# A change to a kernel

A Trainium2 kernel in raw Bass for eight cores. Each change is traced through the code before it is run; then its result is given, and at the end why.

## The inputs

From the reference program:

~~~python
kernel_name = 'mk_metaformer_d2_conv_nchw128_8f74b1'
~~~

The reference program's inputs, by name, type and shape, before any split over the cores:

~~~text
x: float32 [16, 128, 28, 28]
L0_conv_W: float32 [128, 128, 3, 3]
L0_ffn_sigma: float32 [16]
L0_ffn_phi: float32 [4096, 16]
L0_ffn_M_u: float32 [4, 3, 128, 128]
L0_ffn_M_phi_plus: float32 [4, 16, 128, 128]
L0_ffn_M_phi_minus: float32 [4, 16, 128, 128]
L0_ffn_log_weights: float32 [4]
L0_ffn_gumbel: float32 [4]
L1_conv_weights: float32 [128, 128, 3, 3]
L1_conv_bias: float32 [128]
L1_ffn_gate_w: float32 [64, 128]
L1_ffn_gate_b: float32 [64]
L1_ffn_weight1: float32 [64, 129, 512]
L1_ffn_weight2: float32 [64, 513, 128]
~~~

## The kernel

This version passes the check below. Parts that the changes do not touch are left out, as marked.

~~~python
from contextlib import ExitStack
import concourse.bass as bass
from concourse import mybir
F32 = mybir.dt.float32
BF16 = mybir.dt.bfloat16
ALU = mybir.AluOpType
ACT = mybir.ActivationFunctionType
AX_X = mybir.AxisListType.X
CORES = 8
IMAGES = 16
B, C, H, W = IMAGES // CORES, 128, 28, 28
T = H * W
# ... lines 13 to 22 left out
GROUPS = 4
# ... lines 24 to 37 left out
QUAD = 4
CHUNK_QUADS = (13, 12, 12, 12, 13, 12, 12, 12)
CHUNKS = len(CHUNK_QUADS)
ROW_GROUPS = (0, 1, 2, 3), (4, 5), (6,), (7,)
FMAX = QUAD * max(CHUNK_QUADS)
YB = 4
UC = 2 * 3 * B * 2 * QUAD
YR = 2 * B * 2 * QUAD
E, HID, O = 64, 512, 128
HC = HID // 128
TT, NT = 112, T // 112
EG = E // GROUPS
TE = 4
TSTEPS = EG // TE
W2_EARLY = 3
W2_LOADS = 2
W1_STEP = 2
W1_LOADS = EG // W1_STEP
W1_PARTS = (EG * (TSTEPS - 1) // TSTEPS, EG // TSTEPS)
def chunk_start(n):
    return QUAD * sum(CHUNK_QUADS[:n])
# ... lines 59 to 108 left out
    on = {(t.j, t.tap, g) for tiles in DISTANCE_STEPS[:PIECE_STEPS] for g, t in enumerate(tiles) if t.on_act}
# ... lines 110 to 208 left out
        over = m.sb("over", [128, PER_GROUP, TAPS, GROUPS])
# ... lines 210 to 238 left out
        combined, cut = m.sems("combined cut")
# ... lines 240 to 524 left out
def spectral_forward(nc, dram, const, gates, sp_, mat, mat_in, tab, tab_out, x, fp, parts_stored):
    PAD = N_LAG - 1
    wts, hard, sig = gates["wts"], gates["hard"], gates["sig"]
    with ExitStack() as ctx:
# ... lines 529 to 550 left out
        def bank(k, p, ri):
            src = fwd[k][2 * p + ri][:, 0:NF].rearrange("c (q f) -> c q f", f=QUAD)
            return src[:, :, :, None].to_broadcast([128, NF // QUAD, QUAD, 2 if p == 0 else 1])
# ... lines 554 to 678 left out
def banks_of(n):
    nq = CHUNK_QUADS[n]
    return [(y, min(GROUPS, nq - GROUPS * y)) for y in range(-(-nq // GROUPS))]
def store_rows(eng, dram, yc, n, y, quads, y_out):
    for f in range(QUAD):
        if quads == 1:
            own = yc[RG * f + f:RG * (f + 1):QUAD, y, 0:C]
        else:
            own = yc[f:RG * quads:QUAD, y, f * C:(f + 1) * C]
        eng.dma_start(dram["yt"][n, y, f, 0:YR // QUAD * quads], own).then_inc(y_out, 16)
def load_rows(eng, dram, ys, n, y_in):
# ... lines 690 to 692 left out
    for r in range(2):
        first = r * QUAD * nq
        eng.dma_start(ys[first:first + GROUPS * QUAD * full, n], rows[r, 0:GROUPS * QUAD * full]).then_inc(y_in, 16)
        if nq % GROUPS:
            first += GROUPS * QUAD * full
            eng.dma_start(ys[first:first + QUAD, n], rows[r, GROUPS * QUAD * full::GROUPS]).then_inc(y_in, 16)
def spectral_apply(nc, dram, sp_, mat, mat_in, tab, tab_out, gf1, ys, yc_last, idft, rows_in, late_out, idft_in):
# ... lines 700 to 703 left out
    with ExitStack() as ctx:
        m = Mem(nc, ctx, "bm")
        gf = [m.sb("gf0", [128, 2 * FMAX, C])[:], gf1]
        uc = m.sb("uc", [128, 2, FMAX // QUAD, UC])
# ... lines 708 to 716 left out
        def pieces(n):
            out = []
            for y, quads in banks_of(n):
# ... lines 720 to 733 left out
        def gather_rows(eng, group):
            for n in ROW_GROUPS[group]:
                for y, _ in banks_of(n):
                    eng.wait_ge(y_out[y], 16 * QUAD * (uses(n, y) + 1))
                load_rows(eng, dram, ys, n, rows_in[group])
        @block.sync
        def _(sp):
# ... lines 741 to 744 left out
            for n in range(CHUNKS - 1):
# ... lines 746 to 748 left out
                for y, quads in banks_of(n):
                    sp.wait_ge(y_dve if y % 2 else y_act, copies(n, y))
                    store_rows(sp, dram, yc, n, y, quads, y_out[y] if n < CHUNKS - 2 else late_out)
# ... lines 752 to 764 left out
        def _(pe):
            def make(s, q):
                n, odd = divmod(s, 2)
                nf, f0 = QUAD * CHUNK_QUADS[n], chunk_start(n)
# ... lines 769 to 778 left out
            def apply(s, y, quads, ri, columns):
                n, odd = divmod(s, 2)
                nf = QUAD * CHUNK_QUADS[n]
                table = uc[:, n % 2].rearrange("c q (t s) -> c q t s", t=2)
                matrices = by_column(odd, nf)
                first, last = columns.start == 0, quads == 1 or columns.stop == 512
# ... lines 785 to 794 left out
                for g in range(GROUPS):
                    quad = GROUPS * y + (0 if quads == 1 else g)
                    f = ri * nf + QUAD * quad
                    own = slice(f + g, f + g + 1) if quads == 1 else slice(f, f + QUAD)
                    wide = own.stop - own.start
                    mm = pe.matmul(yp[RG * g:RG * (g + 1), y, columns], table[:, quad, ri, YR // 2 * odd:YR // 2 * odd + YR],
                                   matrices[:, columns.start // wide:columns.stop // wide, own],
                                   start=(odd == 0 and ri == 0), stop=(odd == 1 and ri == 1 and last))
                if ri == 1 and last:
                    if (y, quads) == banks_of(n)[-1]:
# ... lines 805 to 809 left out
            for s in range(SETS):
                for q in range(NQ):
                    if s + 1 < SETS:
                        make(s + 1, q)
                    for *piece, steps in pieces(s // 2):
                        if steps == q + 1:
                            apply(s, *piece)
        def take(eng, copy, mine, g_taken, y_taken):
            def matrices(s, q):
                n, odd = divmod(s, 2)
                nf = QUAD * CHUNK_QUADS[n]
                if q == mine:
                    if s == 1:
                        eng.wait_ge(tab_out, 16 * (CHUNKS - 2))
                        eng.wait_ge(uc_copied, 2)
                    if s >= 2:
                        eng.wait_ge(applied, s - 1)
                eng.wait_ge(g_made, s * NQ + q + 1)
                out = by_column(odd, nf)[:, q * EQ:(q + 1) * EQ]
                copy(out, gp[:, q % GB, 0:EQ * 2 * nf].rearrange("p (e f) -> p e f", e=EQ)).then_inc(g_taken, 1)
            def results(n, y, quads):
                last = n == CHUNKS - 1
                if last:
                    eng.wait_ge(g_made, (SETS - 1) * NQ)
                elif uses(n, y):
                    eng.wait_ge(y_out[y], 16 * QUAD * uses(n, y))
                banks = banks_of(n)
                if (y, quads) == banks[-1]:
                    eng.wait_ge(applied, 2 * n + 2)
                else:
                    eng.wait_ge(y_made, sum(len(banks_of(i)) - 1 for i in range(n)) + y + 1)
                wide = 1 if quads == 1 else QUAD
                to, of = (t[:, y, 0:wide * C] for t in (yc_last if last else yc, yp))
                copy(to.rearrange("p (f e) -> p f e", f=wide), of.rearrange("p (e f) -> p f e", f=wide)).then_inc(y_taken, 1)
            for q in range(mine, NQ, 2):
                matrices(0, q)
            for s in range(SETS):
                n, odd = divmod(s, 2)
                mine_left = [(y, quads) for y, quads in banks_of(n) if odd and y % 2 == mine]
                for q in range(mine, NQ, 2):
                    if s + 1 < SETS:
                        matrices(s + 1, q)
                    if mine_left and q >= max(p[4] for p in pieces(n) if p[0] == mine_left[0][0]):
                        results(n, *mine_left.pop(0))
                for y, quads in mine_left:
                    results(n, y, quads)
        @block.scalar
        def _(act):
            take(act, lambda o, i: act.activation(o, i, ACT.Copy), 0, g_act, y_act)
        @block.vector
        def _(dve):
            take(dve, dve.tensor_copy, 1, g_dve, y_dve)
def load_experts(eng, dram, w1, w1_in, loads, first=0):
    for i in loads:
        to, of = ((i - n) * W1_STEP for n in (first, 0))
        eng.dma_start(w1[:, to:to + W1_STEP], dram["w1"][:, of:of + W1_STEP]).then_inc(w1_in[i], 16)
def inverse_and_conv(nc, dram, const, mask, x, ys, yc_last, idft, part, rows_in, late_out, idft_in, room, gate, gate_in,
                     w1a, w1b, w1_in, w2a, w2_in):
    with ExitStack() as ctx:
        m = Mem(nc, ctx, "cc")
        xpad = m.sb("xpad", [128, B, HP, WP])
        w = m.sb("w", [128, TAPS, C])
        bias = m.sb("bias", [128, 1])
        inv = m.banks("inv", 2 * B)
        norm = Norm(nc, ctx, "cn", const, 0, m.banks("stat", QUARTERS), quarter(x), frame_inner(xpad), room)
        acc = inv
        inv_ok, masked, last_out, restored, conv_ok, w_in, framed = m.sems("inv_ok masked last_out restored conv_ok w_in framed")
        last = CHUNKS - 1
        block = ctx.enter_context(nc.Block())
        def loads(n):
            return 2 * (1 + (CHUNK_QUADS[n] % GROUPS > 0))
        @block.sync
        def _(sp):
            sp.wait_ge(late_out, 16 * QUAD * len(banks_of(last - 1)))
            load_rows(sp, dram, ys, last - 1, rows_in[2])
            for y, quads in banks_of(last):
                store_rows(sp, dram, yc_last, last, y, quads, last_out)
            sp.wait_ge(last_out, 16 * QUAD * len(banks_of(last)))
            load_rows(sp, dram, ys, last, rows_in[3])
            sp.dma_start(w[:], dram["w_conv"]).then_inc(w_in, 16)
# ... lines 890 to 896 stand in the diff
            for i in range(W2_LOADS):
                sp.dma_start(w2a[:, i], dram["w2"][:, i]).then_inc(w2_in[i], 16)
        @block.gpsimd
        def _(pool):
            pool.memset(xpad[:, :, 0:HP:HP - 1, :], 0.0).then_inc(framed, 1)
            pool.memset(xpad[:, :, 1:H + 1, 0:WP:WP - 1], 0.0).then_inc(framed, 1)
        @block.tensor
        def _(pe):
            def back(k, p, n):
                used = 2 * QUAD * CHUNK_QUADS[n]
                return pe.matmul(inv[2 * k + p][:, 0:HALF], ys[0:used, n, B * p + k], idft[0:used, n, p],
                                 start=(n == 0), stop=(n == last))
            for group, chunks in enumerate(ROW_GROUPS):
                pe.wait_ge(rows_in[group], 16 * sum(loads(n) for n in chunks))
                for n in chunks:
                    pe.wait_ge(idft_in[n // (CHUNKS // 2)], 16)
                    for k in range(B):
                        for p in range(2):
                            mm = back(k, p, n)
                            if n == last:
                                mm.then_inc(inv_ok, 1)
            norm.pe_means(pe, [(restored, 2 * b + 2) for b in range(B)])
            norm.pe_variances(pe)
            norm.pe_spreads(pe)
            pe.wait_ge(w_in, 32)
            pe.wait_ge(framed, 2)
            for q in range(QUARTERS):
                b, h = divmod(q, 2)
                pe.wait_ge(norm.normed, 2 * b + 2)
                for tap in range(TAPS):
                    dy, dx = divmod(tap, 3)
                    r0 = h * ROWS + dy
                    mm = pe.matmul(acc[q][:, 0:HALF], w[:, tap], xpad[:, b, r0:r0 + ROWS, dx:dx + W],
                                   start=(tap == 0), stop=(tap == TAPS - 1))
# ... lines 931 to 936 stand in the diff
        def _(dve):
            for k in range(B):
                for p in range(2):
                    dve.wait_ge(inv_ok, 2 * k + p + 1)
                    dve.tensor_tensor(part[:, 2 * k + p], inv[2 * k + p][:, 0:HALF], mask[:, p:T:2], ALU.mult).then_inc(masked, 1)
                for p in range(2):
                    dve.wait_ge(masked, 2 * k + p + 1)
                    dve.tensor_tensor(x[:, k, p:T:2], x[:, k, p:T:2], part[:, 2 * k + p], ALU.add).then_inc(restored, 1)
            norm.dve_centre(dve)
            norm.dve_invert(dve)
            norm.dve_scale(dve)
            dve.wait_ge(w_in, 32)
            for q in range(QUARTERS):
                dve.wait_ge(conv_ok, q + 1)
                dve.scalar_tensor_tensor(quarter(x)(q), acc[q][:, 0:HALF], bias[:, 0:1], quarter(x)(q), ALU.add, ALU.add)
def layer1_route(nc, dram, const, x, probs, px, room, gate, gate_in, w2b, w2_in):
    with ExitStack() as ctx:
        m = Mem(nc, ctx, "cr")
        z = m.sb("z", [128, B, T])
        zt = m.sb("zt", [TT, B, NT, C])
        col = m.sb("col", [128, 4])
        top = m.sb("top", [128, 8])
        carry = m.sb("carry", [128, 2])
        turned = m.psum("turned", 4)
        lgp = m.banks("lgp", 2)
        sum_p = m.banks("sum", 1)[0]
        gw, gb = gate
        norm = Norm(nc, ctx, "ctn", const, 1, [turned[:, q] for q in range(QUARTERS)], quarter(x), lambda q: grid(quarter(z)(q)), room)
        lg, rest = (norm.sq.rearrange("p q t -> p (q t)")[:, i * T:(i + 1) * T] for i in range(2))
        pt = z[0:TT].rearrange("p b t -> p (b t)")[:, 0:NT * B * E].rearrange("p (i e) -> p i e", i=NT)
        logits_ok, biased, neg_ok, exp_ok, step, kept = m.sems("logits_ok biased neg_ok exp_ok step kept")
        turn_ok, turn_taken, summed, px_zero = m.sems("turn_ok turn_taken summed px_zero")
        pr = probs
        block = ctx.enter_context(nc.Block())
        @block.sync
        def _(sp):
            for i in range(2):
                if i == 1:
                    sp.wait_ge(norm.spread, QUARTERS)
                sp.dma_start(w2b[i], dram["w2"][:, W2_LOADS, :, i]).then_inc(w2_in[W2_LOADS + i], 16)
        @block.gpsimd
        def _(pool):
            pool.wait_ge(kept, 1)
            pool.memset(px[:], 0.0).then_inc(px_zero, 1)
        @block.tensor
        def _(pe):
            norm.pe_means(pe)
            norm.pe_variances(pe)
            norm.pe_spreads(pe)
            pe.wait_ge(gate_in, 32)
            pe.wait_ge(norm.normed, QUARTERS)
            for h in range(2):
                for k in range(B):
                    mm = pe.matmul(lgp[h][E * k:E * (k + 1), 0:HALF], gw, z[:, k, cols(h)], start=True, stop=True)
                mm.then_inc(logits_ok, 1)
            def turn(banks, source):
                for i in range(NT):
                    mm = pe.transpose(turned[0:TT, banks + i // 4, (i % 4) * C:(i % 4 + 1) * C], source[:, i * TT:(i + 1) * TT],
                                      const["ident"][:])
                mm.then_inc(turn_ok, 1)
            for k in range(B):
                turn(2 * k, z[:, k])
            hold_clock(pe, const, sum_p, HOLD_MAX)
            pe.wait_ge(kept, 1)
            pe.wait_ge(turn_taken, 1)
            turn(0, pr[:])
            hold_clock(pe, const, sum_p, HOLD_TURN)
            pe.wait_ge(turn_taken, 3)
            for k in range(B):
                for i in range(NT):
                    mm = pe.matmul(sum_p[:, E * k:E * (k + 1)], zt[:, k, i], pt[:, i, E * k:E * (k + 1)],
                                   start=(i == 0), stop=(i == NT - 1))
            mm.then_inc(summed, 1)
        @block.scalar
        def _(act):
            norm.act_squares(act)
            norm.act_roots(act)
            act.wait_ge(gate_in, 32)
            for h in range(2):
                act.wait_ge(logits_ok, h + 1)
# ... lines 1017 to 1054 left out
def layer1_experts(nc, dram, const, px, w1a, w1b, w1_in, w2a, w2b, w2_in, probs, x):
# ... lines 1056 to 1059 left out
    with ExitStack() as ctx:
# ... lines 1061 to 1077 left out
        later = w1a[:].rearrange("p e g h -> p (e g h)").rearrange("p (i g c n) -> p i g c n", g=GROUPS, c=HALF_C, n=TE * O)
        def w2(load, i):
# ... lines 1080 to 1084 left out
            return later[:, place, :, i], w1_in[place + (load == LOADS - 1 and i == 1)], 32
# ... lines 1086 to 1090 left out
        def _(sp):
            sp.dma_start(b1[:], dram["b1"]).then_inc(b1_in, 16)
            sp.dma_start(b2[:], dram["b2"]).then_inc(b2_in, 16)
            for load in range(W2_EARLY, LOADS):
                if load < LOADS - 1:
                    sp.wait_ge(w1_used, load - W2_EARLY + 1)
                    sp.dma_start(later[:, load - W2_EARLY], dram["w2"][:, load]).then_inc(w1_in[load - W2_EARLY], 16)
                else:
                    for i in range(HALF_C):
                        sp.wait_ge(w1_used, load - W2_EARLY + 1 + i)
                        sp.dma_start(later[:, load - W2_EARLY, :, i], dram["w2"][:, load, :, i]).then_inc(w1_in[load - W2_EARLY + i], 16)
# ... lines 1102 to 1112 left out
        def _(pe):
# ... lines 1114 to 1130 left out
            for e in range(EG):
                if e % W1_STEP == 0:
                    pe.wait_ge(w1_in[e // W1_STEP], 16)
                if e == TURN_AT:
                    turn(0)
                w1, at = (w1a, e) if e < W1_PARTS[0] else (w1b, e - W1_PARTS[0])
# ... lines 1137 to 1139 left out
                if e % W1_STEP == W1_STEP - 1:
# ... lines 1141 to 1172 left out
        def _(dve):
            dve.wait_ge(b1_in, 16)
            for half in range(2):
                dve.wait_ge(w1_used, (half + 1) * EG // 2 // W1_STEP)
# ... lines 1177 to 1188 left out
def build(nc, dram):
    with ExitStack() as ctx:
# ... lines 1191 to 1195 left out
        parts_stored, late_out = m.sems("parts_stored late_out")
# ... lines 1197 to 1199 left out
        w1_in = [m.sem(f"w1_in{i}") for i in range(W1_LOADS)]
# ... lines 1201 to 1209 left out
        sizes = (CHUNKS * 2 * B * C, B * T, len(banks_of(CHUNKS - 1)) * 512)
# ... lines 1211 to 1215 left out
        with ExitStack() as hats_ctx:
# ... lines 1217 to 1219 left out
            tab = gf1.rearrange("p f e -> p (f e)")[:, 0:NF // QUAD * UC].rearrange("p (q c) -> p q c", c=UC)
# ... lines 1221 to 1223 left out
            spectral_apply(nc, dram, sp_, mat, mat_in, tab, tab_out, gf1, ys, yc_last, idft, rows_in, late_out, idft_in)
        w1a = m.sb("w1a", [128, W1_PARTS[0], GROUPS, HID], side="right")
        w1b = odd.rearrange("p (e g h) -> p e g h", e=W1_PARTS[1], g=GROUPS)
# ... lines 1227 to 1231 left out
        inverse_and_conv(nc, dram, const, mask, x, ys, yc_last, idft, part, rows_in, late_out, idft_in, room, gate, gate_in,
                         w1a, w1b, w1_in, w2a, w2_in)
# ... lines 1234 to 1237 left out
        layer1_experts(nc, dram, const, px, w1a, w1b, w1_in, w2a, w2b, w2_in, probs, x)
def _transform_tables(np):
# ... lines 1240 to 1246 left out
    for n, nq in enumerate(CHUNK_QUADS):
        for i in range(nq):
            y, g = divmod(i, GROUPS)
            groups = min(GROUPS, max(CHUNK_QUADS) - GROUPS * y)
            for r, part in enumerate((re, im)):
                for k in range(QUAD):
                    row = r * QUAD * nq + GROUPS * QUAD * y + groups * k + g
                    inv[row, n] = part[:, chunk_start(n) + QUAD * i + k].reshape(HALF, 2).T * (2.0 / T)
# ... lines 1255 to 1285 left out
SCRATCH = {"utab": (CHUNKS, C, FMAX // QUAD, UC), "yt": (CHUNKS, YB, QUAD, YR // QUAD * GROUPS, C)}
PARTS = {"mat_parts": (SLOTS, K_F, 3, 2, MP), "hat_parts": (128, 3, NF)}
def kernel(**inputs):
# ... lines 1289 to 1293 left out
    dram = {k: nc.dram_tensor(f"in_{k}", a.shape, F32, kind="ExternalInput").ap() for k, a in shared.items()}
    dram["x"] = nc.dram_tensor("in_x", images[0].shape, F32, kind="ExternalInput").ap()
    dram |= {k: nc.dram_tensor(f"scratch_{k}", shape, F32).ap() for k, shape in SCRATCH.items()}
    dram |= {k: nc.dram_tensor(f"scratch_{k}", shape, BF16).ap() for k, shape in PARTS.items()}
    dram["out"] = nc.dram_tensor("out", (C, B, T), F32, kind="ExternalOutput").ap()
# ... lines 1299 to 1303 left out
~~~

## The check

Each version is built for the chip and then run in the instruction-level simulator with its race detector on. The run must end, and the outputs must be finite and agree with the reference within bounds. A version can fail by a data race, a semaphore race, a deadlock, NaN or inf, wrong values, a read of memory that it has not written, or a refusal by the build. The simulator fills memory that was never written with NaN and refuses most reads of bytes that still belong to an earlier tile. The race detector takes semaphore waits and drains, with what follows from them, as order. Queue order serves between TensorE's matmuls and transposes, except in the row-tile case below; on another engine it does not order a compute instruction's write after an earlier compute instruction's read, whatever the distance. It also counts as data races, when nothing orders them, two engines on one PSUM bank and 32-partition quadrant, reads included; two matmuls from different row tiles of one tiling mode into one bank and quadrant; and two Pool instructions in which different Q7 cores both read or both write the same 16 partitions, the cores being counted from each operand's start partition. A wait on an engine's compute instruction covers its earlier compute instructions. Most reads of SBUF or PSUM bytes last written under another tensor's name are refused, padding included.

## Change 1, to the kernel above

~~~diff
--- before.py
+++ after.py
@@ -890,7 +890,6 @@
             sp.dma_start(bias[:], dram["b_conv"]).then_inc(w_in, 16)
             for dst, name in zip(gate, ("gate_w", "gate_b")):
                 sp.dma_start(dst, dram[name]).then_inc(gate_in, 16)
-            load_experts(sp, dram, w1a, w1_in, range(W1_PARTS[0] // W1_STEP))
             sp.wait_ge(inv_ok, 2 * B)
             load_experts(sp, dram, w1b, w1_in, range(W1_PARTS[0] // W1_STEP, W1_LOADS), W1_PARTS[0] // W1_STEP)
             sp.wait_ge(restored, 2 * B)
@@ -931,6 +930,7 @@
                 mm.then_inc(conv_ok, 1)
         @block.scalar
         def _(act):
+            load_experts(act, dram, w1a, w1_in, range(W1_PARTS[0] // W1_STEP))
             norm.act_squares(act)
             norm.act_roots(act)
         @block.vector
~~~

### Trace

1. Hunk 1, at 890: the SP queue loses `load_experts(sp, dram, w1a, w1_in, range(W1_PARTS[0] // W1_STEP))`. It stood after the bias and gate loads and before `sp.wait_ge(inv_ok, 2 * B)`. Hunk 2, at 931: the ACT queue gains the same call as its first work in the block. Touched: `w1a`, `w1_in[0..5]`, `dram["w1"]`.

2. Counts. `EG` = 64/4 = 16 and `TSTEPS` = 4, so `W1_PARTS` = (12, 4). `range(12 // 2)` gives loads 0 to 5. The first trip writes `w1a[:, 0:2]`, the middle one (3) `w1a[:, 6:8]` and the last (5) `w1a[:, 10:12]`, which is the end of the buffer. Each adds 16 to its own semaphore. Loads 6 and 7 stay on SP and go to `w1b` with `first=6`, so their targets are 0:2 and 2:4. No load is lost or doubled.

3. Is the ACT queue legal for these copies? They are plain F32 DRAM-to-SBUF copies. The Trainium skill says that DMAs issued from ACT are hardware-generated like those from SP and run on the same 16 engines. `pe.wait_ge(w1_in[e // W1_STEP], 16)` still meets one full increment before the first reuse. That closes legality and the semaphore counts.

4. Which waits preceded the call on SP? `sp.wait_ge(late_out, 16 * QUAD * len(banks_of(last - 1)))` and `sp.wait_ge(last_out, ...)`. Chunk 6 has 12 quads, hence 3 banks, and the first threshold is 16·4·3 = 192. Chunk 7 likewise gives 192 on `last_out`. The new call on ACT has neither wait in front of it.

5. What does `late_out` protect? In `spectral_apply`, SP runs `store_rows(sp, dram, yc, n, y, quads, y_out[y] if n < CHUNKS - 2 else late_out)`. For n = 6 the twelve DMAs read `yc` and signal only `late_out`. `results` for n = 7 writes `yc_last`, so no reuse of `yc` forces those stores to finish there. The call passes `late_out` into `inverse_and_conv`, where it is first waited for in the printed lines. SP can therefore leave the spectral block with reads of `yc` in flight.

6. Does the block boundary order them? A boundary lines up engine streams, but these SP stores are not known to be complete from it; the Trainium skill says that only the full increment means the data has landed. SP observes `late_out` at 192 inside the new block, and nothing carries that observation to ACT before its first instruction.

7. Are `yc` and `w1a` in shared bytes? `yc` is not an argument of `spectral_apply`, while `yc_last` and `gf1` are, so `yc` belongs to the function's own scope, freed on return. Its allocation, in 708 to 716, is left out. `w1a` is allocated after that return, on the right side: 12·4·512·4 = 98,304 bytes per partition if F32, as the DRAM inputs are.

8. How likely is the overlap? The local scope holds `gf0`, 104·128·4 = 53,248 bytes, and `uc`, 2·13·96·4 = 9,984, plus `yc` and possibly a matrix buffer of similar size. The persistent left tensors stand below. With about 208 KiB usable, `w1a` reaches down to roughly 110 KiB. `yc`, above 62 KiB of local tensors and the persistent ones, plausibly lies inside it. Exact addresses rest on omitted lines.

9. Could another tensor be exposed? `gf0`, `uc` and the matrix buffers are read by engine instructions whose consumers have finished by the boundary. `yc_last` is stored in this block while `part`, `ys` and `yc_last` outlive the allocation of `w1a`, so those bytes are separate. Only `yc` has outstanding reads.

10. ACT's neighbours: `norm.act_squares(act)` follows six issues and reads nothing of `w1a`, so it is only delayed. SP's remaining `w1b` load keeps its `inv_ok` wait, so the buffers under `odd` keep their guard.

11. Weighing: the semaphores, shapes and queue are sound. The riskiest access is the first `w1a` write from ACT against the chunk 6 stores still reading `yc`; the removed order was SP's `late_out` wait. Values may well survive, but the detector needs the missing order only. The forecast is a data race, with the remaining doubt in the unseen placement of `yc`.

Verdict before the run: it fails with a data race (chance of passing: 27 in 100).

### Result

The version failed with a data race.

~~~text
RaceCondition: Single-core race (core 0)
WRITE(k_w1a) without proper synchronization with prior op READ(bm_yc) that updates k_late_out to 16, but this WRITE only waited on k_late_out >= 0. Both are SDMA packets (numbered per (queue, engine) ring, over the whole run, in the order their producers registered them): prior is packets on HWDGE queue of SP (qSPDynamicHW) engines 0,1,2,3,4,5,6,7,8,9,10,11,12,13,14,15 (#132 on engine 0); current is packets on HWDGE queue of Activation (qActDynamicHW) engines 0,1,2,3,4,5,6,7,8,9,10,11,12,13,14,15 (#15 on engine 0): different DMA queues, and nothing but a waited semaphore orders packets across  [cut]
Prior Instruction I-7622 :  SP DMACopy wait:S[bm_y_act]>=13 out=[dt.float32@scratch_yt_set+393216:[[128, 32], [1, 128]]] in=[dt.float32@bm_yc_set:[[8192, 32], [1, 128]]] queue=qSPDynamicHW mode=Copy oob_is_err=True cce_op=AluOpType.bypass single_packet=False ant_dge_precooked=False  update:S[k_late_out]+=16
Current Instruction I-12159 : ACT DMACopy out=[dt.float32@k_w1a_set+8192:[[24576, 128], [1, 4096]]] in=[dt.float32@in_w1_set+8192:[[32768, 128], [1, 4096]]] queue=qActDynamicHW mode=Copy oob_is_err=True cce_op=AluOpType.bypass single_packet=False ant_dge_precooked=True  update:S[k_w1_in2]+=16
~~~

## Trying a fix

Steps 5 and 6 found this fault. `READ(bm_yc)` is chunk 6, bank 0 (393216 = 6 · 65536), the first `late_out` store; `w1_in2` marks ACT's load 2 into `w1a`. ACT needs its own wait for all 192 counts; placing it there keeps the moved queue. The message is cut.

~~~diff
--- before.py
+++ after.py
@@ -931,4 +931,5 @@
         @block.scalar
         def _(act):
+            act.wait_ge(late_out, 16 * QUAD * len(banks_of(last - 1)))
             load_experts(act, dram, w1a, w1_in, range(W1_PARTS[0] // W1_STEP))
             norm.act_squares(act)
~~~

Chunk 6 has 3 banks of 4 stores, so `late_out` ends at exactly 192, and all its stores were issued in the earlier block; the wait cannot deadlock. It orders every chunk 6 read of `yc` before all six `w1a` loads. The `last_out` wait guarded `yc_last`, which outlives the allocation. The remaining risk is another outstanding access under `w1a` in the left-out lines, and it looks small. Chance of passing: 91 in 100.

The patched version passed the check.

The run confirms that ACT's wait for 192 on `late_out` suffices for the check; the patched version was not run on a chip. It cures the fault, and the move stays: the six loads still leave ACT and do not wait for `last_out`. "The `last_out` wait guarded `yc_last`" leaves out the wait's visible role: it stands before `load_rows(sp, dram, ys, last, rows_in[3])`, so that chunk 7's `yt` rows are written before they are read.

## Why change 1 failed

The rule, from the message and the Trainium skill, is that only the full increment means a DMA's data has landed, and that nothing but a waited semaphore, directly or through a chain of waits, orders packets of two queues such as these of SP and ACT.

Before the change, SP issued these loads after its own wait for 192 on `late_out`, the semaphore of the chunk 6 stores. A chip has the same missing order: a late store could send expert weights to `yt`. Whether that timing occurs was not tried on a chip.

The trace in hindsight. Steps 4 to 6 decided it: the lost `late_out` wait, the reads of `yc`, and a boundary that does not show completion. Their counts hold: 3 banks, 12 stores, threshold 192.

Step 11's "the first `w1a` write from ACT" is not borne out: the message names load 2 and reports no pair with load 0.

Steps 7 and 8 rested on left-out allocations, and step 8's 110 KiB was a guess; the report bears out that the bytes are shared. Step 6's "A boundary lines up engine streams" also rested on unprinted behaviour. The patched version puts no `last_out` wait on ACT, so for the check `late_out` alone was enough, in line with what step 9 says of `yc_last`.

To carry over. When a DMA moves to another engine's queue, list every semaphore wait that stood before it on the old queue, and check which of them ordered earlier reads or writes of the bytes that the moved DMA writes, or earlier writes of the bytes that it reads. A freed buffer whose bytes the destination reuses counts too. Each such order must reach the new queue, for instance through a wait or an explicit drain there, or a chain of waits that leads to it.
